# A change to a kernel

A Trainium2 kernel in raw Bass. Each change is traced through the code before it is run; then its result is given, and at the end why.

## The inputs

From the reference program:

~~~python
kernel_name = 'mk_flamingo_gated_d4_seqx_r8_39d388'
~~~

The reference program's inputs, by name, type and shape:

~~~text
x: float32 [32, 64, 128]
ctx_768: float32 [32, 64, 96]
g_xattn: float32 [4]
g_ffn: float32 [4]
L0_xattn_Wq: float32 [128, 128]
L0_xattn_bq: float32 [128]
L0_xattn_Wk: float32 [96, 128]
L0_xattn_bk: float32 [128]
L0_xattn_Wv: float32 [96, 128]
L0_xattn_bv: float32 [128]
L0_ffn_w_gate: float32 [512, 128]
L0_ffn_w_up: float32 [512, 128]
L0_ffn_w_down: float32 [128, 512]
L1_xattn_ln1_g: float32 [128]
L1_xattn_ln1_b: float32 [128]
L1_xattn_ln2_g: float32 [96]
L1_xattn_ln2_b: float32 [96]
L1_xattn_Wq: float32 [128, 128]
L1_xattn_bq: float32 [128]
L1_xattn_Wk: float32 [96, 128]
L1_xattn_bk: float32 [128]
L1_xattn_Wv: float32 [96, 128]
L1_xattn_bv: float32 [128]
L1_xattn_Wo: float32 [128, 128]
L1_xattn_bo: float32 [128]
L1_ffn_gate_w: float32 [16, 128]
L1_ffn_w1: float32 [16, 128, 128]
L1_ffn_w2: float32 [16, 128, 128]
L1_ffn_shared_gu: float32 [256, 128]
L1_ffn_shared_down: float32 [128, 128]
L2_xattn_Wq: float32 [128, 128]
L2_xattn_Wk: float32 [96, 128]
L2_xattn_Wv: float32 [96, 128]
L2_xattn_Wo: float32 [128, 128]
L2_xattn_bo: float32 [128]
L2_ffn_w_gate: float32 [128, 8]
L2_ffn_w1: float32 [8, 128, 256]
L2_ffn_w3: float32 [8, 128, 256]
L2_ffn_w2: float32 [8, 256, 128]
L3_xattn_w_q: float32 [128, 128]
L3_xattn_b_q: float32 [128]
L3_xattn_w_k: float32 [96, 128]
L3_xattn_b_k: float32 [128]
L3_xattn_w_v: float32 [96, 128]
L3_xattn_b_v: float32 [128]
L3_xattn_w_o: float32 [128, 128]
L3_xattn_b_o: float32 [128]
L3_ffn_Wg: float32 [8, 128]
L3_ffn_W1: float32 [8, 352, 128]
L3_ffn_W2: float32 [8, 352, 128]
L3_ffn_W3: float32 [8, 128, 352]
~~~

## The kernel

This version passes the check below. Parts that the changes do not touch are left out, as marked.

~~~python
from contextlib import ExitStack
import numpy as np
import concourse.bass as bass
from concourse import mybir
F32 = mybir.dt.float32
BF16 = mybir.dt.bfloat16
F32R = mybir.dt.float32r
U32 = mybir.dt.uint32
I32 = mybir.dt.int32
ALU = mybir.AluOpType
ACT = mybir.ActivationFunctionType
AX = mybir.AxisListType
P = 128
SEQS, LEN, DIM = 32, 64, 128
CTX = 96
TILES = SEQS * LEN // P
# ... lines 17 to 24 left out
C_IDENT, C_HEAD, C_VALUE, C_SEQ, C_IOTA, C_ABOVE, C_ROW, C_SPILL, C_END = 0, 128, 132, 260, 388, 428, 556, 572, 595
EXPERTS, HALF, HBLOCKS = 8, 8, 23
# ... lines 27 to 59 left out
def build(nc, a, out):
    with ExitStack() as ctx:
        def sb(name, shape, dt=F32):
            return ctx.enter_context(nc.sbuf_tensor(name, shape, dt))
        def sem(name):
            return ctx.enter_context(nc.semaphore(name))
        x = sb("x", [P, TILES, DIM])
        const = sb("const", [P, C_END])
        ident = const[:, C_IDENT:C_HEAD]
# ... lines 69 to 117 left out
        space = sb("space", [P, 6144])
        q_nat = space[:, 0:1536].rearrange("p (n c) -> p n c", n=3)
        q_tmp = space[:, 1536:3072].rearrange("p (n c) -> p n c", n=3)
# ... lines 121 to 130 left out
        sil = space[:, 3072:4096].rearrange("p (r c) -> p r c", r=2)
        hid = space[:, 4096:5120].rearrange("p (r c) -> p r c", r=2)
        hq_t = space[:, 5120:6144].rearrange("p (r c) -> p r c", r=2)
        hq = sb("hq", [P, 2, INNER], BF16)
        hqT = sb("hqT", [P, 2, 4, P], BF16)
        xT = sb("xT", [P, TILES, P])
        v1 = xT
        gate_nat = sb("gate_nat", [16, 2, P])
        gate_w = sb("gate_w", [P, 3, 16])
        logit = sb("logit", [P, TILES, 16])
        cent = sb("cent", [P, TILES, 16])
        ex = sb("ex", [P, TILES, 16])
        rmax = sb("rmax", [P, TILES])
        rz = sb("rz", [P, TILES])
        rzi = sb("rzi", [P, TILES])
        best = sb("best", [P, TILES, 8])
        besti = sb("besti", [P, TILES, 8], U32)
        bestf = sb("bestf", [P, TILES, 8])
        wk = sb("wk", [P, TILES, 4])
        hit = sb("hit", [P, TILES, 16])
        hitw = sb("hitw", [P, TILES, 16])
        ew = sb("ew", [P, TILES, 17])
        w_nat = space[:, 3072:5376].rearrange("p (r k c) -> p r k c", r=2, k=3)
        w_raw = space[:, 5376:6144].rearrange("p (k c) -> p k c", k=2)
        w_mask = sb("w_mask", [P, 2, P])
        x_split = sb("x_split", [P, 2, TILES, P])
        x_hi, x_lo = x_split[:, 0, :, :].bitcast(F32R), x_split[:, 1, :, :].bitcast(F32R)
        w_hi, w_lo = sb("w_hi", [P, 2, 2, P], F32R), sb("w_lo", [P, 2, 2, P], F32R)
        w_dn = sb("w_dn", [P, 2, P])
        sg = sb("sg", [P, 2, 512])
        h = space[:, 0:3072].rearrange("p (r c q) -> p r c q", r=2, c=3)
        w_block = sb("w_block", [P, EXPERTS * (704 + 384)])
        empty = w_block[:, 0:HBLOCKS * ROW].rearrange("p (a d) -> p a d", d=ROW)
        xq, xqT = (w_block[:, 4400 + 1024 * r:4400 + 1024 * r + 1024].bitcast(BF16).rearrange("p (t q) -> p t q", q=P) for r in (1, 2))
# ... lines 165 to 171 stand in the diff
        b_note = b_x[:, :, 0:6].rearrange("p r (k c) -> p r k c", c=3)
        b_pick = sb("b_pick", [P, 2, 2, 2])
        b_meta = sb("b_meta", [P, 6, 2])
        b_to = sb("b_to", [P, 6], U32)
        y_rows = x_split
        hits = sb("hits", [P, 2, TILES, EXPERTS])
        hit_pos = sb("hit_pos", [P, 2, TILES, EXPERTS])
        counted = sb("counted", [P, TILES * EXPERTS])
        runs = sb("runs", [P, 2, HALF, EXPERTS])
        blocks_of = sb("blocks_of", [P, 4, EXPERTS])
        beyond = space[:, 5376:5376 + HBLOCKS * EXPERTS].rearrange("p (b e) -> p b e", e=EXPERTS)
        owner_f = sb("owner_f", [P, BLOCKS])
        owner = sb("owner", [1, BLOCKS], I32)
        slot_f = sb("slot_f", [P, 2, TILES])
        slot = sb("slot", [P, 2, TILES], U32)
        ps = ctx.enter_context(nc.psum_tensor("ps", [P, 8, 512], F32))
        p_score = ps[:, 0:4, 0:256]
        p_o, p_sum = ps[:, 5, 0:P], ps[:, 5, P:2 * P]
        p_in = ps[:, 6, 0:256]
        p_v = ps[:, 7, 0:256]
        setup_loaded, later_loaded = sem("setup_loaded"), sem("later_loaded")
        x_loaded, ctx_all_loaded, q_loaded = sem("x_loaded"), sem("ctx_all_loaded"), sem("q_loaded")
        setup_zero = sem("setup_zero")
        setup_pad = sem("setup_pad")
        setup_done, later_done = sem("setup_done"), sem("later_done")
        gates_done = sem("gates_done")
        ctx_loaded = [sem("ctx_loaded0"), sem("ctx_loaded1")]
        ln_link = sem("ln_link")
        xn_ready = sem("xn_ready")
        xnn_ready = sem("xnn_ready")
        row_done, row_copied, x_biased = sem("row_done"), sem("row_copied"), sem("x_biased")
        x_stats, ctx_stats, moe_stats = sem("x_stats"), sem("ctx_stats"), sem("moe_stats")
        in_turned, in_copied = sem("in_turned"), sem("in_copied")
        qk_projected, v_projected = sem("qk_projected"), sem("v_projected")
        qk_copied, v_copied = sem("qk_copied"), sem("v_copied")
        scored, top_ready, centered, exped = sem("scored"), sem("top_ready"), sem("centered"), sem("exped")
        p_turned, p_copied_act = sem("p_turned"), sem("p_copied_act")
        split_cleared = sem("split_cleared")
        roots_ready, k_spread = sem("roots_ready"), sem("k_spread")
        attended, sum_inverted, normed = sem("attended"), sem("sum_inverted"), sem("normed")
        o_turned, o_copied, y_done = sem("o_turned"), sem("o_copied"), sem("y_done")
        x_done = sem("x_done")
        qw_step, qw_rounded, qw_turned, qw_copied = sem("qw_step"), sem("qw_rounded"), sem("qw_turned"), sem("qw_copied")
        q_gu_ready, hs_top, hs_floor, q_stats = sem("q_gu_ready"), sem("hs_top"), sem("hs_floor"), sem("q_stats")
        q_down = sem("q_down")
        xq_asked, xq_scaled = sem("xq_asked"), sem("xq_scaled")
        xq_ready, xq_turned, xq_copied = sem("xq_ready"), sem("xq_turned"), sem("xq_copied")
        gu_ready, silu_done, hid_ready = sem("gu_ready"), sem("silu_done"), sem("hid_ready")
        hs_ready, hq_scaled, hq_ready = sem("hs_ready"), sem("hq_scaled"), sem("hq_ready")
        hq_turned, hq_copied = sem("hq_turned"), sem("hq_copied")
        moe_xn, x_turned, x_copied = sem("moe_xn"), sem("x_turned"), sem("x_copied")
        gate_turned, gate_copied = sem("gate_turned"), sem("gate_copied")
        logits_done, logits_copied = sem("logits_done"), sem("logits_copied")
        route_link, route_asked, route_exp = sem("route_link"), sem("route_asked"), sem("route_exp")
        w_loaded = [sem("w_loaded0"), sem("w_loaded1")]
        w_turned, w_copied = sem("w_turned"), sem("w_copied")
        w_part, w_turned2 = sem("w_part"), sem("w_turned2")
        units_up, units_silu, units_h = sem("units_up"), sem("units_silu"), sem("units_h")
        moe_y, moe_used = sem("moe_y"), sem("moe_used")
        x_masked, x_low, x_high = sem("x_masked"), sem("x_low"), sem("x_high")
        w_masked, w_low, w_high = sem("w_masked"), sem("w_low"), sem("w_high")
        stored = sem("stored")
# ... lines 234 to 240 stand in the diff
        quad_aggregated, quad_var_ready, quad_rooted = sem("quad_aggregated"), sem("quad_var_ready"), sem("quad_rooted")
        half_cleared = sem("half_cleared")
        pair_normed, pair_turned, pair_copied = sem("pair_normed"), sem("pair_turned"), sem("pair_copied")
        b_loaded = [sem(f"b_loaded{r}") for r in range(6)]
        b_turned, b_copied, b_up = sem("b_turned"), sem("b_copied"), sem("b_up")
        b_silu, b_hid = sem("b_silu"), sem("b_hid")
        b_down, y_copied = sem("b_down"), sem("y_copied")
        b_noted, b_weighed, b_aimed = sem("b_noted"), sem("b_weighed"), sem("b_aimed")
        rows_numbered = sem("rows_numbered")
        y_stored = [sem(f"y_stored{r}") for r in range(4)]
        y_loaded = [sem(f"y_loaded{g}") for g in range(4)]
        added, combined = sem("added"), sem("combined")
        added_pool, combined_pool = sem("added_pool"), sem("combined_pool")
        def dram(name, rows, wide):
            return nc.dram_tensor(name, (rows, wide), F32, kind="Internal").ap()
        expert_rows = [[dram(f"expert_rows{L}{h}", HBLOCKS * P, ROW) for h in range(2)] for L in (2, 3)]
        expert_results = [[dram(f"expert_results{L}{h}", 2 * HALF * P + HBLOCKS * P, DIM) for h in range(2)] for L in (2, 3)]
        ctx_d = a["ctx_768"].rearrange("(t b) s d -> t (b s) d", b=2)
        out_d = out.rearrange("(t b) s d -> (b s) t d", b=2)
        class Moe:
            def __init__(self, layer, experts, shared, pieces, turned):
                self.layer, self.experts, self.shared = layer, experts, shared
                self.pieces, self.turned = pieces, turned
                self.passes = experts + shared
                self.units = 4 * len(pieces)
        MOES = {1: Moe(1, 16, 1, [(0, 128)], True)}
        base_units, base_passes, base_turned, base_loads = {}, {}, {}, {}
        u = p_ = tn = 0
        for L, m in MOES.items():
            base_units[L], base_passes[L], base_turned[L] = u, p_, tn
# ... lines 271 to 318 left out
        def att_pool(pool, A):
            def body(at):
# ... lines 321 to 334 left out
                if A.L == 3 and (i := at(4)) is not None:
                    if i.t < 4:
                        add_late(pool, BLOCK[2], i.t)
# ... lines 338 to 340 left out
                if step in (1, 5):
                    quad_roots(pool, step // 4, 4 * BLOCK[A.L].n + step // 4 + 1)
                if step in (1, 2, 5, 6):
                    norm_pair(pool, BLOCK[A.L], (1, 2, 5, 6).index(step))
# ... lines 345 to 427 left out
        def heads_vector(dve, A):
            def body(at):
# ... lines 430 to 457 left out
                if step in (1, 5):
                    aggregate_quad(dve, BLOCK[A.L], step // 4)
                if step == 8:
                    choose_experts(dve, BLOCK[A.L], 0)
                if step == 9:
                    place_rows(dve, BLOCK[A.L], 0)
# ... lines 464 to 479 left out
        def norm_roots(dve, first, last=None, done=None, tiles=range(TILES)):
# ... lines 481 to 506 left out
        def att_scalar(act, A):
            def body(at):
                if (i := at(5)) is not None:
                    free_again(act, attended, A.base, i, 2)
                    act.wait_ge(p_turned, A.base + i.t + 1)
                    act.copy(probT[:, i.par, 0, :], ps[:, 4, 0:P]).then_inc(p_copied_act, 1)
                if (i := at(1)) is not None:
# ... lines 514 to 520 left out
                    else:
                        act.copy(inT[:, r, 0, :], p_in[:, 0:P])
                        act.copy(ctxT[:, i.t, :], p_in[:, P:2 * P]).then_inc(in_copied, 1)
                if A.L == 1 and (i := at(6)) is not None:
                    act.wait_ge(o_turned, A.obase + i.t + 1)
                    free_again(act, y_done, A.obase, i, 2)
                    act.copy(oT[:, i.par, :], A.p_oT).then_inc(o_copied, 1)
# ... lines 528 to 540 left out
        def heads_scalar(act, A):
            def body(at):
                def copy_probs(i, half):
                    act.wait_ge(p_turned, A.base2 + 2 * i.t + half + 1)
                    act.copy(probT[:, i.par, 4 * half:4 * half + 4, :],
# ... lines 546 to 549 left out
                if (i := at(2)) is not None:
# ... lines 551 to 558 left out
                    act.copy(vz[:, i.t % 4, :, :, :].rearrange("p n m c -> p n (m c)").rearrange("p n (q c) -> p n q c", c=16)[:, :, 0:4:3, :],
# ... lines 560 to 563 left out
                if (i := at(1)) is not None:
                    act.wait_ge(in_turned, A.base + i.t + 1)
                    free_again(act, qk_projected, A.base, i, 2)
                    act.copy(inT[:, i.par, 0, :], p_in[:, 0:P]).then_inc(in_copied, 1)
# ... lines 568 to 570 left out
                if step in (2, 3, 6, 7):
                    copy_pair(act, BLOCK[A.L], (2, 3, 6, 7).index(step))
                if step == 8:
                    copy_logits(act, BLOCK[A.L], 0)
                if step == 9:
                    choice_weights(act, BLOCK[A.L], 0)
            tile_steps(act, body, ATT_DEPTH)
        def att_tensor(pe, A):
            wq, wk_, wv, wo = (att_w[:, A.L, n, :] for n in range(4))
            def body(at):
                if (i := at(5)) is not None:
                    pe.wait_ge(exped, A.base + i.t + 1)
                    free_again(pe, p_copied_act, A.base, i, 1)
                    pe.transpose(ps[:, 4, 0:P], prob[:, i.par, 0:P], ident).then_inc(p_turned, 1)
# ... lines 585 to 588 left out
                if (i := at(1)) is not None:
# ... lines 590 to 596 left out
                    pe.transpose(p_in[:, 0:P], (xnn if A.L == 1 else xn)[:, r, :], ident)
                    pe.transpose(p_in[:, P:2 * P], (ctx_norm if A.L == 1 else ctx_nat)[:, r, :], ident).then_inc(in_turned, 1)
                if A.L == 1 and (i := at(6)) is not None:
                    pe.wait_ge(normed, A.base + i.t + 1)
                    free_again(pe, o_copied, A.obase, i, 1)
                    pe.transpose(A.p_oT, on[:, i.par, :], ident).then_inc(o_turned, 1)
# ... lines 603 to 624 left out
        def heads_tensor(pe, A):
            wq, wk_, wv, wo = (att_w[:, A.L, n, :] for n in range(4))
            def body(at):
                def turn_probs(i, half):
                    free_again(pe, p_copied_act, A.base2 + half, i, 1, per=2)
                    for m in range(4):
                        last = pe.transpose(ps[:, 4, P * m:P * m + P], prob[:, i.par, 512 * half + P * m:512 * half + P * m + P], ident)
# ... lines 632 to 643 left out
                if (i := at(2)) is not None:
# ... lines 645 to 649 left out
                    if pairs_turned_until(i.t + 2 - 10):
                        pe.wait_ge(pair_copied, BLOCK[A.L].n * 8 + pairs_turned_until(i.t + 2 - 10))
# ... lines 652 to 659 left out
                if (i := at(1)) is not None:
# ... lines 661 to 663 left out
                    pe.transpose(p_in[:, 0:P], xn[:, i.par, :], ident).then_inc(in_turned, 1)
# ... lines 665 to 690 left out
                if step in (2, 3, 6, 7):
                    pe.wait_ge(v_copied, A.base + min(step + 9, TILES))
                    turn_pair(pe, BLOCK[A.L], (2, 3, 6, 7).index(step))
                if step == 8:
                    pe.wait_ge(v_copied, A.base + TILES)
                    route_logits(pe, BLOCK[A.L], 0)
                if step == 9:
                    rank_rows(pe, BLOCK[A.L], 0)
# ... lines 699 to 800 left out
        def qff_turn_weights(act):
            for n in range(3):
                act.wait_ge(qw_turned, n + 2)
                act.copy(qw[:, n, :], p16[:, 1024 * (n % 2):1024 * (n % 2) + 512]).then_inc(qw_copied, 1)
        def qff_scalar(act):
# ... lines 806 to 811 left out
            for g in range(4):
# ... lines 813 to 815 left out
                act.copy(xqT[:, 4 * g:4 * g + 4, :], p16[:, 1024 * (g % 2):1024 * (g % 2) + 512].rearrange("p (t q) -> p t q", q=P)).then_inc(xq_copied, 1)
            act.wait_ge(q_gu_ready, 1)
            def body(at):
# ... lines 819 to 828 left out
                if (i := at(3)) is not None:
                    act.wait_ge(hq_turned, i.t + 1)
                    free_again(act, q_down, 0, i, 2)
                    act.copy(hqT[:, i.par, :, :], p_hq.rearrange("p (c q) -> p c q", q=P)).then_inc(hq_copied, 1)
# ... lines 833 to 894 left out
        def weights_sync(sp, M, n):
            r = n.par
            wait_free(sp, w_turned, 0, 1, n)
            if isinstance(n.n, int) and n.n == 0:
                gu = a["L1_ffn_shared_gu"]
                sp.dma_start(w_nat[:, r, 0, 0:P], gu[0:P, :]).then_inc(w_loaded[r], 16)
                sp.dma_start(w_nat[:, r, 1, 0:P], gu[P:2 * P, :]).then_inc(w_loaded[r], 16)
                sp.dma_start(w_nat[:, r, 2, 0:P], a["L1_ffn_shared_down"]).then_inc(w_loaded[r], 16)
            else:
                sp.dma_start(w_nat[:, r, 0, 0:P], a["L1_ffn_w1"][n.n - 1]).then_inc(w_loaded[r], 16)
                sp.dma_start(w_nat[:, r, 2, 0:P], a["L1_ffn_w2"][n.n - 1]).then_inc(w_loaded[r], 16)
# ... lines 906 to 911 left out
        def turn_weights(pe, M, n):
            L, r = M.layer, n.par
            pe.wait_ge(w_loaded[r], 16 * loads_until(L, n, n.half))
            wait_free(pe, w_copied, base_turned[L], 1, n, 1)
            pe.transpose(ps[:, BANK_T, 0:P], w_nat[:, r, 0, 0:P], ident)
            if isinstance(n.n, int) and n.n == 0:
                pe.transpose(ps[:, BANK_T, P:2 * P], w_nat[:, r, 1, 0:P], ident)
            pe.transpose(ps[:, BANK_T + 1, 0:P], w_nat[:, r, 2, 0:P], ident).then_inc(w_turned, 1)
        def turn_tokens(pe, L):
            for k in range(2):
                last = pe.transpose(ps[:, 7, 16 * k:16 * k + 16], gate_nat[:, k, :], ident[0:16, 0:16])
# ... lines 923 to 925 left out
            for g in range(4):
# ... lines 927 to 929 left out
                for j in range(4):
                    last = pe.transpose(ps[:, BANK_G[g % 2], P * j:P * j + P], xn_all[:, 4 * g + j, :], ident)
                last.then_inc(x_turned, 1)
            for g in range(4):
                pe.wait_ge(x_copied, 4 * (L - 1) + g + 1)
                for t in range(4 * g, 4 * g + 4):
                    last = pe.matmul(ps[:, BANK_Y[1], 16 * t:16 * t + 16], xT[:, t, :], gate_w[:, L - 1, :], start=True, stop=True)
            last.then_inc(logits_done, 1)
        def copy_tokens(act, L):
            act.wait_ge(gate_turned, 1)
            act.copy(gate_w[:, 0:3:2, :], ps[:, 7, 0:32].rearrange("p (k e) -> p k e", k=2)).then_inc(gate_copied, 1)
            copy_weights(act, MOES[1], Pass(0, 0, 0, 0))
            for g in range(4):
                act.wait_ge(x_turned, 4 * (L - 1) + g + 1)
                act.copy(xT[:, 4 * g:4 * g + 4, :], ps[:, BANK_G[g % 2], :].rearrange("p (t q) -> p t q", q=P)).then_inc(x_copied, 1)
            split_scalar(act, MOES[1], Pass(0, 0, 0, 0))
            for g in range(4):
                act.wait_ge(x_masked, g + 1)
                act.copy(x_hi[:, 4 * g:4 * g + 4, :], xn_all[:, 4 * g:4 * g + 4, :]).then_inc(x_high, 1)
            act.wait_ge(logits_done, L)
            act.copy(logit[:, :, :], ps[:, BANK_Y[1], 0:256].rearrange("p (t e) -> p t e", e=16)).then_inc(logits_copied, 1)
            act.wait_ge(route_asked, 1)
            act.activation(ex[:, :, :], cent[:, :, :], ACT.Exp).then_inc(route_exp, 1)
        def moe_tensor(pe, M):
            L, nc_ = M.layer, len(M.pieces)
# ... lines 955 to 959 left out
            def body(n, more):
# ... lines 961 to 965 left out
                def down(g):
# ... lines 967 to 970 left out
                    for j in range(4):
                        for c, (off, size) in enumerate(M.pieces):
                            last = pe.matmul(ps[:, BANK_Y[g % 2], P * j:P * j + P], h[0:size, g % 2, c, P * j:P * j + P],
                                             w_dn[0:size, r, :], start=(c == 0), stop=(c == nc_ - 1))
                    last.then_inc(moe_y, 1)
                for g in range(4):
                    for c, (off, size) in enumerate(M.pieces):
# ... lines 978 to 983 left out
                        for kind, bank in enumerate((BANK_G, BANK_U)[:2 if up else 1]):
                            p_unit = ps[0:size, bank[s], :]
                            pe.matmul(p_unit, w_hi[:, r, kind, off:off + size], high, start=True, stop=False)
                            pe.matmul(p_unit, w_hi[:, r, kind, off:off + size], low, start=False, stop=False)
                            last = pe.matmul(p_unit, w_lo[:, r, kind, off:off + size], high, start=False, stop=True)
# ... lines 989 to 998 left out
        def moe_scalar(act, M):
            L, nc_ = M.layer, len(M.pieces)
            ub, yb = base_units[L], 4 * base_passes[L]
            copy_tokens(act, L)
            def body(n, more):
                r = n.par
                up = L != 1 or (isinstance(n.n, int) and n.n == 0)
                for g in range(4):
                    for c, (off, size) in enumerate(M.pieces):
                        k = g * nc_ + c
                        act.wait_ge(units_up, ub + M.units * n.n + k + 1)
                        if up:
                            if ub + M.units * n.least + k - 1 > 0:
                                act.wait_ge(units_h, ub + M.units * n.n + k - 1)
                            act.activation(sg[0:size, k % 2, :], ps[0:size, BANK_G[k % 2], :], ACT.Silu).then_inc(units_silu, 1)
                        else:
                            wait_free_group(act, moe_y, yb, n, g, 2)
                            act.activation(h[0:size, g % 2, c, :], ps[0:size, BANK_G[k % 2], :], ACT.Silu).then_inc(units_h, 1)
# ... lines 1017 to 1021 left out
        def copy_weights(act, M, n):
            L, r = M.layer, n.par
# ... lines 1024 to 1026 left out
            if isinstance(n.n, int) and n.n == 0:
                act.copy(w_raw[:, 0:2, 0:P], ps[:, BANK_T, 0:256].rearrange("p (k q) -> p k q", k=2))
            else:
                act.copy(w_raw[:, 0, 0:P], ps[:, BANK_T, 0:P])
            act.copy(w_dn[:, r, :], ps[:, BANK_T + 1, 0:P]).then_inc(w_copied, 1)
        def split_vector(dve, M, n):
            L, r = M.layer, n.par
# ... lines 1034 to 1043 left out
        def split_scalar(act, M, n):
            L, r = M.layer, n.par
# ... lines 1046 to 1049 left out
            act.copy(w_hi[:, r, kinds, 0:wide], w_mask[:, kinds, 0:wide]).then_inc(w_high, 1)
        def moe_vector(dve, M):
            L, nc_ = M.layer, len(M.pieces)
# ... lines 1053 to 1057 left out
            for g in range(4):
                some = slice(4 * g, 4 * g + 4)
                dve.wait_ge(x_copied, 4 * (L - 1) + g + 1)
                dve.tensor_scalar(xn_all[:, some, :].bitcast(U32), xT[:, some, :].bitcast(U32), HIGH_BITS, None,
                                  ALU.bitwise_and).then_inc(x_masked, 1)
                dve.wait_ge(x_masked, 4 * (L - 1) + g + 1)
                dve.tensor_tensor(x_lo[:, some, :], xT[:, some, :], xn_all[:, some, :], ALU.subtract).then_inc(x_low, 1)
# ... lines 1065 to 1096 left out
            def body(n, more):
# ... lines 1098 to 1112 left out
                for g in range(4):
                    for c, (off, size) in enumerate(M.pieces):
                        k = g * nc_ + c
                        if up:
                            dve.wait_ge(units_silu, sb_[L] + M.units * n.n + k + 1)
                            wait_free_group(dve, moe_y, yb, n, g, 2)
                            dve.tensor_tensor(h[0:size, g % 2, c, :], sg[0:size, k % 2, :], ps[0:size, BANK_U[k % 2], :],
# ... lines 1120 to 1124 left out
                    if g:
                        add(g - 1)
                add(3)
            expert_passes(dve, M, body)
        sb_ = {1: 0}
        route_links = [0]
        def wide(col, n):
            return col.unsqueeze(2).broadcast_to([P, TILES, n])
        def norm_tokens(dve, L):
            dve.wait_ge(x_stats, 16 * (L + 1))
            norm_roots(dve, 0)
            for g in range(4):
                for t in range(4 * g, 4 * g + 4):
                    ins = dve.tensor_scalar(xn_all[:, t, :], x[:, t, :], moments[:, 0, t, 0:1], rstd[:, 0, t:t + 1],
                                            ALU.subtract, ALU.mult)
                ins.then_inc(moe_xn, 1)
            def linked(ins):
                route_links[0] += 1
                ins.then_inc(route_link, 1)
                dve.wait_ge(route_link, route_links[0])
            return linked
        class Blocks:
            def __init__(self, layer, wide, pieces):
                self.layer, self.wide, self.pieces = layer, wide, pieces
                self.spans = [(128, slice(0, 256))] + [(size, slice(P * c, P * c + P)) for c, (off, size) in enumerate(pieces) if c == 2]
                self.n = layer - 2
                self.base = BLOCKS * self.n
                self.rows, self.results = expert_rows[self.n], expert_results[self.n]
                self.by_token = [r[0:2 * HALF * P, :].rearrange("(k p t) d -> k p t d", k=2, t=HALF) for r in self.results]
            def count(self, ring, r, b):
# ... lines 1155 to 1161 stand in the diff
            return col.unsqueeze(2).broadcast_to([P, HALF, n])
        def linked_route(dve, ins):
            route_links[0] += 1
            ins.then_inc(route_link, 1)
            dve.wait_ge(route_link, route_links[0])
        def aggregate_quad(dve, B, q):
            dve.wait_ge(x_stats, 16 * B.layer + 4 * q + 4)
            aggregate(dve, q)
        def aggregate(dve, q):
            for t in range(4 * q, 4 * q + 4):
                ins = dve.bn_aggr(moments[:, 0, t, :], stats[:, 0, t, :])
            ins.then_inc(quad_aggregated, 1)
        def quad_roots(pool, q, count):
            some = slice(4 * q, 4 * q + 4)
            pool.wait_ge(half_cleared, 1)
            pool.wait_ge(quad_aggregated, count)
            pool.tensor_scalar(quad_var[:, :], moments[:, 0, some, 1], EPS, None, ALU.add).then_inc(quad_var_ready, 1)
            pool.wait_ge(quad_var_ready, count)
            pool.tensor_tensor(rstd[:, 0, some], quad_var[:, :], minus_half[:, :], ALU.pow).then_inc(quad_rooted, 1)
            pool.wait_ge(quad_rooted, count)
        def norm_pair(eng, B, p):
            for t in range(2 * p, 2 * p + 2):
                ins = eng.tensor_scalar(xn_all[:, t, :], x[:, t, :], moments[:, 0, t, 0:1], rstd[:, 0, t:t + 1],
                                        ALU.subtract, ALU.mult)
            ins.then_inc(pair_normed, 1)
        def pair_bank(p):
            return ps[:, 7, 256:512] if p < 4 or p % 2 else ps[:, 4, 256:512]
        def turn_pair(pe, B, p):
            pe.wait_ge(pair_normed, 8 * B.n + p + 1)
            lag = 1 if p < 5 else 2
            if 8 * B.n + p + 1 - lag > 0:
                pe.wait_ge(pair_copied, 8 * B.n + p + 1 - lag)
            for j in range(2):
                last = pe.transpose(pair_bank(p)[:, P * j:P * j + P], xn_all[:, 2 * p + j, :], ident)
            last.then_inc(pair_turned, 1)
        def copy_pair(act, B, p):
            act.wait_ge(pair_turned, 8 * B.n + p + 1)
            act.copy(xT[:, 2 * p:2 * p + 2, :], pair_bank(p).rearrange("p (t q) -> p t q", q=P)).then_inc(pair_copied, 1)
        def route_logits(pe, B, h):
            pe.wait_ge(pair_copied, 8 * B.n + 4 * h + 4)
            for j in range(HALF):
                last = pe.matmul(ps[:, 7, 384 + 16 * j:400 + 16 * j], xT[:, HALF * h + j, :], gate_w[:, B.layer - 1, :], start=True, stop=True)
            last.then_inc(logits_done, 1)
        def copy_logits(act, B, h):
            act.wait_ge(logits_done, 2 * B.n + h + 2)
            act.copy(logit[:, half_tiles(h), :], ps[:, 7, 384:512].rearrange("p (t e) -> p t e", e=16)).then_inc(logits_copied, 1)
        def choice_weights(act, B, h):
            if B.layer == 2:
                act.wait_ge(route_asked, h + 2)
                act.activation(rz[:, half_tiles(h)], rmax[:, half_tiles(h)], ACT.Tanh, scale=0.5).then_inc(route_exp, 1)
        def choose_experts(dve, B, h):
            E, some = EXPERTS, half_tiles(h)
# ... lines 1214 to 1217 left out
            if B.layer == 2:
# ... lines 1219 to 1229 left out
        def rank_rows(pe, B, h):
            wide = HALF * EXPERTS
# ... lines 1232 to 1235 left out
        def place_rows(dve, B, h):
            E, some, wide = EXPERTS, half_tiles(h), HALF * EXPERTS
            gate = gates[:, 4 + B.layer:5 + B.layer]
# ... lines 1239 to 1271 left out
            if B.layer == 2:
# ... lines 1273 to 1288 left out
        def blocks_vector(dve, B):
            dve.wait_ge(x_stats, 16 * (B.layer + 1))
# ... lines 1291 to 1295 left out
            for s in range(BLOCKS + 2):
                if s < BLOCKS:
# ... lines 1298 to 1310 left out
                    for size, some in B.spans:
                        ins = dve.tensor_tensor(b_hT[0:size, s % 2, some], sg[0:size, s % 2, some], ps[0:size, BANK_BU[s % 2], some], ALU.mult)
# ... lines 1313 to 1322 left out
                        dve.wait_ge(y_loaded[j // 2], 32 * (B.n + 1))
                    else:
                        dve.wait_ge(added, 4 * B.n + j + 1)
                    for t in range(2 * j, 2 * j + 2):
                        ins = dve.tensor_tensor(x[:, t, :], x[:, t, :], y_rows[:, k, t, :], ALU.add)
                    ins.then_inc(combined if k else added, 1)
                if B.layer == 2 and 42 <= s < 46:
                    dve.wait_ge(combined, s - 42 + 1)
                    for t in range(2 * (s - 42), 2 * (s - 42) + 2):
                        ins = dve.bn_stats(stats[:, 0, t, :], x[:, t, :])
                    linked_route(dve, ins)
        def add_results(eng, g, k):
            for t in range(4 * g, 4 * g + 4):
                ins = eng.tensor_tensor(x[:, t, :], x[:, t, :], y_rows[:, k, t, :], ALU.add)
            return ins
        def combine(dve, B, groups):
            for g in groups:
                dve.wait_ge(y_loaded[g], 32 * (B.n + 1))
                add_results(dve, g, 0).then_inc(added, 1)
                dve.wait_ge(added, 9)
                add_results(dve, g, 1).then_inc(combined, 1)
                dve.wait_ge(combined, 9)
        def add_late(pool, B, j):
            pool.wait_ge(y_loaded[2 + j // 2], 32 * (B.n + 1))
            for k, done in enumerate((added_pool, combined_pool)):
                for t in range(HALF + 2 * j, HALF + 2 * j + 2):
                    ins = pool.tensor_tensor(x[:, t, :], x[:, t, :], y_rows[:, k, t, :], ALU.add)
                ins.then_inc(done, 1)
                pool.wait_ge(done, j + 1)
        def combine_pool(pool, B, g):
            pool.wait_ge(y_loaded[g], 32 * (B.n + 1))
# ... lines 1354 to 1376 stand in the diff
                act.wait_ge(w3_copied, EXPERTS)
            for s in range(-1, BLOCKS):
                if s + 1 < BLOCKS:
                    if s >= 1:
                        act.wait_ge(b_up, B.base + s)
                    if (s + 1) % HBLOCKS == 0:
                        act.wait_ge(owners_ready, 2 * B.n + (s + 1) // HBLOCKS + 1)
                    expert = act.value_load(owner[0:1, s + 1:s + 2], min_val=0, max_val=EXPERTS - 1)
                    act.copy(b_w[:, (s + 1) % 2, 0:2 * W], w_up[:, bass.ds(expert, 1), 0:2 * W].rearrange("p a n -> p (a n)"))
                    act.wait_ge(b_turned, B.base + s + 2)
                    act.copy(b_xT[:, (s + 1) % 2, :], ps[:, BANK_X, 0:P]).then_inc(b_copied, 1)
                if s >= 0:
                    act.wait_ge(b_up, B.base + s + 1)
                    if s >= 2:
                        act.wait_ge(b_hid, B.base + s - 1)
# ... lines 1392 to 1426 stand in the diff
            def turn_rows(b):
                pe.wait_ge(b_loaded[b % 6], 16 * B.count(6, b % 6, b))
                if b >= 1:
                    pe.wait_ge(b_copied, B.base + b)
                pe.transpose(ps[:, BANK_X, 0:P], b_x[:, b % 6, NOTE:ROW], ident).then_inc(b_turned, 1)
            expert = {}
            def own(b):
                if b == HBLOCKS:
                    pe.wait_ge(owners_ready, 2 * B.n + 2)
                expert[b] = pe.value_load(owner[0:1, b:b + 1], min_val=0, max_val=EXPERTS - 1)
            own(0)
            own(1)
            turn_rows(0)
            for s in range(BLOCKS + 2):
                if s + 1 < BLOCKS:
                    turn_rows(s + 1)
                if s < BLOCKS:
                    pe.wait_ge(b_copied, B.base + s + 1)
                    if s >= 2:
                        pe.wait_ge(b_hid, B.base + s - 1)
                    for k, bank in enumerate((BANK_BG, BANK_BU)):
                        for c, (off, size) in enumerate(B.pieces):
                            last = pe.matmul(ps[0:size, bank[s % 2], P * c:P * c + P],
                                             b_w[:, s % 2, W * k + off:W * k + off + size],
                                             b_xT[:, s % 2, :], start=True, stop=True)
                    last.then_inc(b_up, 1)
                if s >= 2:
                    b = s - 2
                    pe.wait_ge(b_hid, B.base + b + 1)
                    if b >= 2:
                        pe.wait_ge(y_copied, B.base + b - 1)
                    for c, (off, size) in enumerate(B.pieces):
                        last = pe.matmul(ps[:, BANK_BY[b % 2], 0:P], b_hT[0:size, b % 2, P * c:P * c + P],
                                         w_down[0:size, bass.ds(expert[b], 1), c, :].rearrange("p a n -> p (a n)"),
                                         start=(c == 0), stop=(c == nc_ - 1))
# ... lines 1462 to 1480 stand in the diff
                sp.wait_ge(y_stored[r], 16 * B.count(4, r, end - (end - r) % 4))
            for g in range(2 * h, 2 * h + 2):
                for k in range(2):
                    sp.dma_start(y_rows[:, k, 4 * g:4 * g + 4, :],
                                 B.by_token[h][k, :, 4 * (g % 2):4 * (g % 2) + 4, :]).then_inc(y_loaded[g], 16)
        def store_tokens(sp, g):
            sp.dma_start(out_d[:, 4 * g:4 * g + 4, :], x[:, 4 * g:4 * g + 4, :]).then_inc(stored, 16)
        def blocks_sync(sp, B):
            if B.layer == 3:
                for e in range(2, EXPERTS):
                    load_expert(sp, e)
            def load_rows(b):
                if b % HBLOCKS == 0:
                    sp.wait_ge(rows_placed[b // HBLOCKS], 16 * 2 * HALF * (B.n + 1))
                at = P * (b % HBLOCKS)
                sp.dma_start(b_x[:, b % 6, :], B.rows[b // HBLOCKS][at:at + P, :]).then_inc(b_loaded[b % 6], 16)
            for b in range(6):
                load_rows(b)
            for b in range(BLOCKS):
                if b + 6 < BLOCKS:
                    sp.wait_ge(b_turned, B.base + b + 1)
                    sp.wait_ge(b_aimed, B.base + b + 1)
# ... lines 1503 to 1508 stand in the diff
                    store_tokens(sp, g)
            load_results(sp, B, 1)
        def blocks_pool(pool, B):
            pool.wait_ge(rows_zeroed, 64)
            def place(t, k):
                to = bass.IndirectOffsetOnAxis(ap=slot[:, k, t:t + 1], axis=0)
                pool.indirect_dma_start(B.rows[t // HALF], to, sent[:, t, :], None).then_inc(rows_placed[t // HALF], 16)
            pool.wait_ge(pair_normed, 8 * B.n + 4)
            pool.wait_ge(slots_ready, 2 * B.n + 1)
            for j in range(2 * HALF):
                place(j // 2, j % 2)
            pool.wait_ge(pair_normed, 8 * B.n + 8)
            pool.wait_ge(slots_ready, 2 * B.n + 2)
            for j in range(4):
                place(HALF + j // 2, j % 2)
            for b in range(BLOCKS):
                pool.wait_ge(b_aimed, B.base + b + 1)
                pool.wait_ge(y_copied, B.base + b + 1)
                to = bass.IndirectOffsetOnAxis(ap=b_to[:, b % 6:b % 6 + 1], axis=0)
                pool.indirect_dma_start(B.results[b // HBLOCKS], to, b_y[:, b % 4, :], None).then_inc(y_stored[b % 4], 16)
                if b + 4 < 2 * HALF:
                    place(HALF + (b + 4) // 2, b % 2)
        NAMES = {0: ("L0_xattn_Wq", "L0_xattn_Wk", "L0_xattn_Wv", None),
                 1: ("L1_xattn_Wq", "L1_xattn_Wk", "L1_xattn_Wv", "L1_xattn_Wo"),
                 2: ("L2_xattn_Wq", "L2_xattn_Wk", "L2_xattn_Wv", "L2_xattn_Wo"),
                 3: ("L3_xattn_w_q", "L3_xattn_w_k", "L3_xattn_w_v", "L3_xattn_w_o")}
        COLS = [(0, 0, "L0_xattn_bq"), (0, 1, "L0_xattn_bk"), (1, 0, "L1_xattn_bq"), (1, 1, "L1_xattn_bk"),
                (3, 0, "L3_xattn_b_q"), (3, 1, "L3_xattn_b_k")]
        ROWS = [(0, 0, "L0_xattn_bv"), (1, 0, "L1_xattn_bv"), (1, 1, "L1_xattn_bo"), (2, 1, "L2_xattn_bo"),
                (3, 0, "L3_xattn_b_v"), (3, 1, "L3_xattn_b_o")]
# ... lines 1539 to 1544 left out
        def setup_sync(sp):
# ... lines 1546 to 1550 left out
            def weights(L):
                for k, name in enumerate(NAMES[L]):
# ... lines 1553 to 1606 left out
        def setup_vector(dve):
            dve.wait_ge(const_loaded, 16)
            dve.wait_ge(setup_loaded, SETUP)
            dve.wait_ge(setup_pad, 1)
            dve.tensor_copy(ident16[:, :], ident).then_inc(setup_done, 1)
        def later_pool(pool):
            pool.wait_ge(later_loaded, LATER)
            pool.memset(vz[:, :, :, :, :], 0.0)
            pool.memset(even_odd[:, :, :, :], 0.0).then_inc(split_cleared, 1)
            pool.wait_ge(split_cleared, 1)
            for L in range(2, 4):
                for j in range(2):
                    pool.tensor_copy(even_odd[:, L - 2, j, :].rearrange("p (a e c) -> p a e c", e=2, c=HEAD)[:, :, j, :],
                                     att_w[:, L, 2, :].rearrange("p (a e c) -> p a e c", e=2, c=HEAD)[:, :, j, :])
            pool.memset(sent[:, :, NOTE - 1], 0.0)
            pool.memset(minus_half[:, :], -0.5).then_inc(half_cleared, 1)
            pool.tensor_copy(sent[:, :, 2], row_number)
            pool.tensor_scalar(sent[:, :, 5], row_number, float(HALF * P), None, ALU.add).then_inc(rows_numbered, 1)
            for L in (1, 3):
                ins = pool.tensor_scalar(value_bias[:, L, :], ones[:, :], value_col[:, L:L + 1], None, ALU.mult)
            ins.then_inc(later_done, 1)
        block = ctx.enter_context(nc.Block())
        @block.sync
        def _(sp):
            later = setup_sync(sp)
            sp.wait_ge(setup_pad, 1)
            att_sync(sp, ATT[0])
            later()
            sp.wait_ge(zero_ready, 2)
            for n in range(2):
                for h in range(2):
                    sp.dma_start(expert_rows[n][h].rearrange("(p a) d -> p a d", p=P), empty[:, :, :]).then_inc(rows_zeroed, 16)
            sp.wait_ge(rows_zeroed, 64)
            sp.wait_ge(x_done, 32)
# ... lines 1641 to 1648 stand in the diff
            sp.wait_ge(combined_pool, 5)
            store_tokens(sp, 3)
            sp.wait_ge(stored, 64)
        @block.gpsimd
        def _(pool):
            setup_pool(pool)
            qff_round_weights(pool)
            later_pool(pool)
            qff_pool(pool)
            for L in (2, 3):
                att_pool(pool, ATT[L])
                blocks_pool(pool, BLOCK[L])
            combine_pool(pool, BLOCK[3], 3)
        @block.scalar
        def _(act):
            act.wait_ge(setup_loaded, SETUP)
            act.activation(gates[:, :], gates[:, :], ACT.Tanh).then_inc(gates_done, 1)
            for L in range(4):
                if L == 1:
                    act.wait_ge(later_loaded, LATER)
                    act.wait_ge(later_done, 1)
                if L < 2:
                    att_scalar(act, ATT[L])
                else:
                    heads_scalar(act, ATT[L])
                if L == 0:
                    qff_turn_weights(act)
                if L == 0:
                    qff_scalar(act)
                elif L == 1:
                    moe_scalar(act, MOES[1])
                else:
                    blocks_scalar(act, BLOCK[L])
        @block.tensor
        def _(pe):
# ... lines 1684 to 1686 left out
            for L in range(4):
# ... lines 1688 to 1702 left out
                else:
                    blocks_tensor(pe, BLOCK[L])
        @block.vector
        def _(dve):
# ... lines 1707 to 1709 left out
            for L in range(4):
# ... lines 1711 to 1715 left out
                else:
                    blocks_vector(dve, BLOCK[L])
            combine(dve, BLOCK[3], (2,))
_INS = ["x", "ctx_768", "g_xattn", "g_ffn",
# ... lines 1720 to 1729 left out
        "L3_ffn_Wg", "L3_ffn_W1", "L3_ffn_W2", "L3_ffn_W3"]
# ... lines 1731 to 1745 left out
~~~

## The check

Each version is built for the chip and then run in the instruction-level simulator with its race detector on. The run must end, and the outputs must be finite and agree with the reference within bounds. A version can fail by a data race, a semaphore race, a deadlock, NaN or inf, wrong values, a read of memory that it has not written, or a refusal by the build. The simulator fills memory that was never written with NaN and refuses most reads of bytes that still belong to an earlier tile.

## Change 1, to the kernel above

~~~diff
--- before.py
+++ after.py
@@ -165,7 +165,8 @@
         w_up = w_block[:, 0:EXPERTS * 704].rearrange("p (e n) -> p e n", e=EXPERTS)
         w_down = w_block[:, EXPERTS * 704:].rearrange("p (e c n) -> p e c n", e=EXPERTS, c=3)
         b_hT = space[:, 704:1472].rearrange("p (r n) -> p r n", r=2)
-        b_w = space[:, 3072:4480].rearrange("p (r n) -> p r n", r=2)
+        b_w = xT.rearrange("p t q -> p (t q)")[:, 0:1408].rearrange("p (r n) -> p r n", r=2)
+        w_store = [space[:, at:at + 1120] for at in (3072, 4192, 0, 1120)]
         b_xT = space[:, 1472:1728].rearrange("p (r q) -> p r q", r=2)
         b_y = space[:, 1728:2240].rearrange("p (r d) -> p r d", r=4)
         b_x = space[:, 2240:2240 + 6 * ROW].rearrange("p (r d) -> p r d", r=6)
@@ -234,7 +235,7 @@
         const_loaded = sem("const_loaded")
         zero_ready, rows_zeroed = sem("zero_ready"), sem("rows_zeroed")
         w2_loaded = sem("w2_loaded")
-        w3_loaded = [sem("w3_loaded0"), sem("w3_loaded1")]
+        w3_loaded = [sem(f"w3_loaded{r}") for r in range(4)]
         w3_turned, w3_copied = sem("w3_turned"), sem("w3_copied")
         hits_ready, ranked, slots_ready, owners_ready = sem("hits_ready"), sem("ranked"), sem("slots_ready"), sem("owners_ready")
         rows_placed = [sem("rows_placed0"), sem("rows_placed1")]
@@ -1155,7 +1156,8 @@
                 return self.n * len(range(r, BLOCKS, ring)) + b // ring + 1
         BLOCK = {2: Blocks(2, 256, [(0, 128), (128, 128)]), 3: Blocks(3, 352, [(0, 128), (128, 128), (256, 96)])}
         BANK_X, BANK_BG, BANK_BU, BANK_BY = 0, (1, 3), (2, 4), (6, 7)
-        BANK_W = ((0, 1, 5), (2, 3, 6))
+        def weight_banks(e):
+            return (0, 1, 5) if e % 2 == 0 else (2, 3, 4 if e == 1 else 6)
         def half_tiles(h):
             return slice(HALF * h, HALF * h + HALF)
         def wide_half(col, n):
@@ -1354,23 +1356,23 @@
             add_results(pool, g, 0).then_inc(added_pool, 1)
             pool.wait_ge(added_pool, 5)
             add_results(pool, g, 1).then_inc(combined_pool, 1)
+        def copy_expert(act, e):
+            act.wait_ge(w3_turned, e + 1)
+            for k in range(2):
+                act.copy(w_up[:, e, 352 * k:352 * k + 352], ps[:, weight_banks(e)[k], 0:352])
+            act.copy(w_down[:, e, :, :], ps[:, weight_banks(e)[2], 0:384].rearrange("p (c q) -> p c q", q=P)).then_inc(w3_copied, 1)
         def blocks_scalar(act, B):
             W = B.wide
-            def copy_expert(e):
-                act.wait_ge(w3_turned, e + 1)
-                for k in range(2):
-                    act.copy(w_up[:, e, 352 * k:352 * k + 352], ps[:, BANK_W[e % 2][k], 0:352])
-                act.copy(w_down[:, e, :, :], ps[:, BANK_W[e % 2][2], 0:384].rearrange("p (c q) -> p c q", q=P)).then_inc(w3_copied, 1)
             if B.layer == 3:
-                for e in range(2):
-                    copy_expert(e)
+                for e in range(2, 4):
+                    copy_expert(act, e)
             for p in range(4, 8):
                 copy_pair(act, B, p)
             copy_logits(act, B, 1)
             choice_weights(act, B, 1)
             if B.layer == 3:
-                for e in range(2, EXPERTS):
-                    copy_expert(e)
+                for e in range(4, EXPERTS):
+                    copy_expert(act, e)
             if B.layer == 2:
                 act.wait_ge(w2_loaded, 64)
             else:
@@ -1392,35 +1394,38 @@
                     for size, some in B.spans:
                         ins = act.activation(sg[0:size, s % 2, some], ps[0:size, BANK_BG[s % 2], some], ACT.Silu)
                     ins.then_inc(b_silu, 1)
+            if B.layer == 2:
+                for e in range(2):
+                    copy_expert(act, e)
+        def turn_expert(pe, e):
+            r, bank = e % 4, weight_banks(e)
+            pe.wait_ge(w3_loaded[r], 16 * 7 * (e // 4 + 1))
+            if e >= 2:
+                pe.wait_ge(w3_copied, e - 1)
+            for k in range(2):
+                for c, (off, size) in enumerate(BLOCK[3].pieces):
+                    at = 384 * k + P * c
+                    pe.transpose(ps[:, bank[k], off:off + size], w_store[r][0:size, at:at + P], ident[0:size, 0:size])
+            for c, (off, size) in enumerate(BLOCK[3].pieces):
+                last = pe.transpose(ps[0:size, bank[2], P * c:P * c + P], w_store[r][:, 768 + off:768 + off + size], ident)
+            last.then_inc(w3_turned, 1)
         def blocks_tensor(pe, B):
             L, W, nc_ = B.layer, B.wide, len(B.pieces)
             x_ready(pe, 2 * L + 1)
-            def turn_expert(e):
-                r = e % 2
-                pe.wait_ge(w3_loaded[r], 16 * 7 * (e // 2 + 1))
-                if e >= 2:
-                    pe.wait_ge(w3_copied, e - 1)
-                for k in range(2):
-                    for c, (off, size) in enumerate(B.pieces):
-                        pe.transpose(ps[:, BANK_W[r][k], off:off + size], w_nat[0:size, r, k, P * c:P * c + P], ident[0:size, 0:size])
-                for c, (off, size) in enumerate(B.pieces):
-                    last = pe.transpose(ps[0:size, BANK_W[r][2], P * c:P * c + P], w_nat[:, r, 2, off:off + size], ident)
-                last.then_inc(w3_turned, 1)
             if L == 3:
-                for e in range(2):
-                    turn_expert(e)
+                for e in range(2, 4):
+                    turn_expert(pe, e)
             pe.wait_ge(ranked, 2 * B.n + 1)
             pe.wait_ge(owners_ready, 2 * B.n + 1)
             for p in range(4, 8):
                 turn_pair(pe, B, p)
             route_logits(pe, B, 1)
             if L == 3:
-                for e in range(2, 4):
-                    turn_expert(e)
+                turn_expert(pe, 4)
             rank_rows(pe, B, 1)
             if L == 3:
-                for e in range(4, EXPERTS):
-                    turn_expert(e)
+                for e in range(5, EXPERTS):
+                    turn_expert(pe, e)
                 pe.wait_ge(w3_copied, EXPERTS)
             else:
                 pe.wait_ge(w2_loaded, 64)
@@ -1462,19 +1467,22 @@
                     last.then_inc(b_down, 1)
                 if s + 2 < BLOCKS:
                     own(s + 2)
+            if L == 2:
+                for e in range(2):
+                    turn_expert(pe, e)
         def blocks_weights(sp):
             for k, name in enumerate(("L2_ffn_w1", "L2_ffn_w3")):
                 sp.dma_start(w_up[:, :, 256 * k:256 * k + 256], a[name].rearrange("e d h -> d e h")).then_inc(w2_loaded, 16)
             for c in range(2):
                 sp.dma_start(w_down[:, :, c, :], a["L2_ffn_w2"][:, P * c:P * c + P, :].rearrange("e p d -> p e d")).then_inc(w2_loaded, 16)
         def load_expert(sp, e):
-            r = e % 2
-            if e >= 2:
-                sp.wait_ge(w3_turned, e - 1)
+            r = e % 4
+            if e >= 4:
+                sp.wait_ge(w3_turned, e - 3)
             for k, name in enumerate(("L3_ffn_W1", "L3_ffn_W2")):
                 for c, (off, size) in enumerate(BLOCK[3].pieces):
-                    sp.dma_start(w_nat[0:size, r, k, P * c:P * c + P], a[name][e, off:off + size, :]).then_inc(w3_loaded[r], 16)
-            sp.dma_start(w_nat[:, r, 2, 0:352], a["L3_ffn_W3"][e]).then_inc(w3_loaded[r], 16)
+                    sp.dma_start(w_store[r][0:size, 384 * k + P * c:384 * k + P * c + P], a[name][e, off:off + size, :]).then_inc(w3_loaded[r], 16)
+            sp.dma_start(w_store[r][:, 768:1120], a["L3_ffn_W3"][e]).then_inc(w3_loaded[r], 16)
         def load_results(sp, B, h):
             end = HBLOCKS * (h + 1) - 1
             for r in range(4):
@@ -1503,6 +1511,8 @@
                     load_rows(b + 6)
                 if b == 30:
                     load_results(sp, B, 0)
+                if B.layer == 2 and b in (14, 22):
+                    load_expert(sp, b // 22)
             if B.layer == 3:
                 sp.wait_ge(combined, 8)
                 for g in range(2):
@@ -1641,8 +1651,6 @@
             blocks_weights(sp)
             moe_sync(sp, MOES[1])
             blocks_sync(sp, BLOCK[2])
-            for e in range(2):
-                load_expert(sp, e)
             blocks_sync(sp, BLOCK[3])
             sp.wait_ge(combined, 9)
             store_tokens(sp, 2)
~~~

### Trace

1. Hunks in order.
- `b_w` moves from `space[3072:4480]` to the first 1408 floats of `xT`. `w_store` gives four 1120-float slots in `space`: 3072, 4192, 0, 1120.
- `w3_loaded` grows from two semaphores to four.
- `BANK_W` becomes `weight_banks(e)`: even e (0,1,5), e=1 (2,3,4), other odd (2,3,6).
- `copy_expert` moves out. Act runs e=0,1 after its layer 2 loop, e=2,3 at the layer 3 start, and 4..7 after `choice_weights`.
- `turn_expert` moves out. PE runs 0,1 after its layer 2 loop, 2,3 at the layer 3 start, 4 before `rank_rows`, and 5..7 after.
- `load_expert` uses `e % 4` and waits only for e>=4. Layer 2 `blocks_sync` issues e=0 at b=14 and e=1 at b=22. The old loop in the sync block goes.

2. Slot geometry. Up pieces sit at 384k+128c, the last at 384+256..768, and `W3` at 768:1120. The ranges are 3072:4192, 4192:5312, 0:1120 and 1120:2240. `beyond` starts at 5376. `b_note` takes 6 of the 7 columns of a row before the 128 data columns, so ROW looks like 135, and `b_x` would cover 2240:3050. No slot meets `b_x` or `beyond`. Slots 2 and 3 cover `b_hT` (704:1472), `b_xT` (1472:1728) and `b_y` (1728:2240).

3. Does `b_w` in `xT` overwrite live tokens? In layer 2 the first `b_w` write, at s=-1, comes after `copy_logits(act, B, 1)`, which waits `logits_done` 2n+3. That increment is on the last matmul reading `xT`, and matmuls complete in program order, so both half 0 and half 1 reads are over. Width: 2x704=1408 of 2048, and layer 3 uses all 704 per slot. Within the loop, slot reuse still waits `b_up` at B.base+s. In layer 3, `copy_pair` p=0 writes `xT` after `pair_turned`, which PE raises after its last layer 2 matmul on `b_w`. The new home is free at both ends.

4. Loads of e=0 and e=1 during layer 2. At b=14 SP has waited `b_turned` 15 and `b_aimed` 15. The earlier tenant is `w_nat`, read by PE transposes of layer 1, which precede `b_turned` on PE. The old `b_w` tenant has gone. `b // 22` gives 0 for 14 and 1 for 22; both satisfy b+6<46, and the branch does not depend on that anyway. Each load is 6+1 DMAs, so its semaphore reaches 112, and `turn_expert` waits 16*7*1.

5. Loads of e=2 and e=3 have no wait of their own. Could they overwrite `b_hT`, `b_xT` or `b_y` of layer 2? SP issues them after `load_results(sp, B, 1)`, which waits all four `y_stored[r]` up to end=45. For r=1 this is block 45, r=0 block 44, r=3 block 43, r=2 block 42. Each store waited `y_copied`, which follows that block's down matmul, which reads `b_hT`. The `b_xT` reads are earlier on PE. All three tenants are finished. Whether layer 3 attention uses space 0:2240 stands in left-out lines; the visible tenants of that range are layer 0 quantised buffers, `h` of layer 1, and block buffers.

6. Ring reuse. e=4 waits `w3_turned`>=1, meaning e=0 turned; e=5 waits 2; e=6 waits 3; e=7 waits 4. Each names exactly the slot's last reader, and that reader had waited the full 112, so no increment of the second load can satisfy the first wait. Second waits are 224.

7. Layer 3 writes into slots 2 and 3. `b_xT` is written by act after `act.wait_ge(w3_copied, EXPERTS)`, so all turns are over. `b_hT` follows `b_silu`, and `b_y` follows `b_down`. These are covered too. The early `load_rows` calls touch only 2240 and up.

8. PSUM at the end of layer 2. PE at s=47 has waited `b_hid` for block 45. DVE raises it after reading banks 2/4, and after act's read of banks 1/3 through `b_silu`. Bank 0 was last read for `b_copied` 46, waited at s=45. Banks 6 and 7 may still be read for `y_copied` of blocks 44 and 45, and e=1 avoids bank 6 by using 4. Bank 5 was last used in attention or ranking, before DVE's block loop. Act reads 0,1,5 while PE writes 2,3,4; no shared bank.

9. Does PE enter layer 3 attention and overwrite banks 0 to 5 before act copies e=0,1? PE has no direct `w3_copied` wait there. Its first printed write is `pe.transpose(p_in[:, 0:P], ...)` in bank 6. Projections need `inT`, copied by act through `in_copied`, and act reaches that only after `copy_expert(act, 1)` in its FIFO. Score, probability and output banks depend on those projections. So the dependency chain stands in for the missing wait; the projection lines, among others, are left out, so the exact first write is not visible.

10. Weight destination. `copy_expert` for e=0 writes `w_up[:, 0, 0:704]` and `w_down[:, 0]` while layer 2 weights were there. Act's own reads of `w_up` precede its copy into `b_xT`, whose `b_copied` PE awaits before the `b_up` that act awaits. PE's dynamic `w_down` reads precede the turn whose `w3_turned` act awaits. Nothing else prints a read of them.

11. `w_down` copies take all 128 partitions, though c=2 transposes only fill 96. Could bank 4 columns 256:384 in partitions 96..127 be unwritten? `turn_probs` wrote four full 128-column blocks of bank 4 in layer 2. For bank 5 the printed attention parts use only 0:256; layer 1 bank names are left out. The old version read the same bank 5 with only another attention in between, whose printed writes have the same shape. Matmul reads `w_down[0:96]` for that piece, so no value is affected.

12. Progress in layer 3. PE turns 2 (`w3_copied`>=1) and 3 (>=2), both met by act's tail of layer 2. Act copies 2 and 3, then pairs. PE turns 4 (>=3), ranks, then turns 5 (>=4). Turn 6 needs copy 4, which act makes after `choice_weights`; this needs DVE's `choose_experts`, fed by logits PE issued earlier. Loads 6 and 7 need turns 2 and 3. The final count is 8 on both sides. No cycle.

13. Layer 3 banks: e=2 takes (0,1,5) and e=3 takes (2,3,6) where e=0 and e=1 stood after attention, with the same sets. Before `rank_rows` only (0,1,5) is written again, after copy 2. e=5 on (2,3,6) awaits copy 3. The bank used by `rank_rows` is left out, but both sets were already cycled around it.

14. Operand legality: `xT.rearrange(...)` is called on the tensor itself, where other printed views slice first; the language's own form shows `tensor.rearrange`, so refusal looks unlikely. Transposes keep shapes [96,128] to [128,96] with the 96 identity.

15. Weighing: no fault follows from the printed lines. The riskiest new access is PE's layer 3 attention reusing banks 0 to 5 after the early turns, closed by `in_copied` coming from act behind `copy_expert`; next are loads 2 and 3, closed by the `y_stored` waits. The remaining doubt lies in left-out attention lines and the space aliases. The forecast is a pass.

Verdict before the run: it passes the check (chance of passing: 77 in 100).

### Result

The version passed the check. It also gave the right result on a Trainium2 chip.

## Why change 1 passed

A near version failed with a data race:

~~~text
PsumBankConflict: PSUM bank conflict (core 0): PE WRITE(ps) and the earlier Activation READ(ps) both use PSUM bank 4, partitions 0-31, and nothing orders them: the earlier instruction is Activation instruction #801 and engine PE is only synchronized with Activation instructions through #795.
Prior Instruction I-4118 : ACT TensorCopy out=[dt.float32@w_block_set+6784:[[8704, 128], [1, 384]]] in=[dt.float32@ps_set+2048:[[4096, 128], [1, 384]]]  update:S[w3_copied]++1
[cut]
~~~

From that version to this one:

~~~diff
--- before.py
+++ after.py
@@ -1157,5 +1157,6 @@
         BLOCK = {2: Blocks(2, 256, [(0, 128), (128, 128)]), 3: Blocks(3, 352, [(0, 128), (128, 128), (256, 96)])}
         BANK_X, BANK_BG, BANK_BU, BANK_BY = 0, (1, 3), (2, 4), (6, 7)
-        BANK_W = ((0, 1, 5), (2, 3, 4))
+        def weight_banks(e):
+            return (0, 1, 5) if e % 2 == 0 else (2, 3, 4 if e == 1 else 6)
         def half_tiles(h):
             return slice(HALF * h, HALF * h + HALF)
@@ -1359,6 +1360,6 @@
             act.wait_ge(w3_turned, e + 1)
             for k in range(2):
-                act.copy(w_up[:, e, 352 * k:352 * k + 352], ps[:, BANK_W[e % 2][k], 0:352])
-            act.copy(w_down[:, e, :, :], ps[:, BANK_W[e % 2][2], 0:384].rearrange("p (c q) -> p c q", q=P)).then_inc(w3_copied, 1)
+                act.copy(w_up[:, e, 352 * k:352 * k + 352], ps[:, weight_banks(e)[k], 0:352])
+            act.copy(w_down[:, e, :, :], ps[:, weight_banks(e)[2], 0:384].rearrange("p (c q) -> p c q", q=P)).then_inc(w3_copied, 1)
         def blocks_scalar(act, B):
             W = B.wide
@@ -1398,5 +1399,5 @@
                     copy_expert(act, e)
         def turn_expert(pe, e):
-            r, bank = e % 4, BANK_W[e % 2]
+            r, bank = e % 4, weight_banks(e)
             pe.wait_ge(w3_loaded[r], 16 * 7 * (e // 4 + 1))
             if e >= 2:
~~~

The sharpest place is the third bank of an odd expert in `weight_banks`.

In the near version every odd expert used bank 4. The message's copy reads `ps_set+2048`, which is 4 × 512, so bank 4. It writes `w_block_set+6784`, which is 5632 + 3 × 384, so it is `copy_expert` for e=3. The later PE write is likely `turn_pair` p=4 of layer 3, since the message does not name it: `pair_bank(4)` is `ps[:, 4, 256:512]`. PE reaches it right after turning e=3, and its wait `pair_copied` 8+4+1-1 = 12 was already met by pair 3, copied before `copy_expert(act, 3)`. Nothing orders the two.

Here `4 if e == 1 else 6` puts e=3 in bank 6. The late pairs use banks 4 and 7, and the next printed write to bank 6 is e=5, after `w3_copied` 4. The bank of `rank_rows` is left out.

For e=1, bank 4 is safe: it is copied at the end of layer 2, and later bank 4 writes depend on attention inputs that act copies only afterwards. Bank 6 would have met `p_in`, which PE writes early in attention (not run).

The deciding rule is the PSUM skill page's: two engines must be kept apart per bank and quadrant, whatever the columns. The message applies it.

The trace in hindsight. The forecast was right. One statement in step 12 is false, without effect on the verdict: in layer 3 `choice_weights` does nothing, because its body stands under `if B.layer == 2`, so copy 4 does not need DVE's `choose_experts` for half 1. It needs turn 4 and, ahead of it in act's queue, the late pair copies and `copy_logits(act, B, 1)`. Step 9 decided e=0 and e=1, through act's queue order before `in_copied`; it rested partly on left-out projection lines. Step 13 is the thin one: it accepted (2,3,6) for e=3 because the old code used the same set, and never set it against `pair_bank`, the place where the near version broke. Steps 5 and 8 leaned on left-out attention and ranking lines, and step 13 did not see the bank of `rank_rows`. The simulator pass settles step 14's doubt about `xT.rearrange` and, for the simulator, step 11's doubt about unwritten columns. The correct chip result is one observation and proves no ordering.

To carry over. When PSUM turns move to new points in the program, follow each bank from the copy out of it to the next TensorE write of that bank by any helper, other columns included, and find the wait that covers that copy.
